# A change to a kernel

A Trainium2 kernel in Tile for eight cores. Each change is traced through the code before it is run; then its result is given, and at the end why.

## The inputs

From the reference program:

~~~python
kernel_name = 'mk_adj_resnorm_d2_adj_256_fabafa'
def setup_float32(seed: int = 0):
    np.random.seed(seed)
    _w = jnp.asarray
    def _rec_inputs():
        import jax
        import jax.numpy as jnp
        _gk = jax.random.key(0)
        x = -0.0002928 + 1 * jax.random.normal(jax.random.fold_in(_gk, 1), (16, 1024, 256), jnp.float32)
        _a = jax.random.bernoulli(jax.random.fold_in(_gk, 2), 0.03125, (1024, 1024))
        _a = jnp.logical_or(_a, jnp.swapaxes(_a, -1, -2))
        _a = jnp.logical_or(_a, jnp.eye(1024, dtype=bool))
        _af = _a.astype(jnp.float32)
        _af = _af * jax.random.uniform(jax.random.fold_in(_gk, 3), (1024, 1024), jnp.float32, 0.05, 5.06092)
        adj = _af
        return x, adj
    x, adj = _rec_inputs()
    def _L0_gnn_setup():
        import jax, jax.numpy as jnp
        import numpy as np
        HEADS = 4
        key = jax.random.key(0)
        k1, k2, k3 = jax.random.split(key, 3)
        B, N, C = (16, 1024, 256)
        x = jax.random.normal(k1, (B, N, C), dtype=jnp.float32)
        para = jnp.ones((1, C, 32, 32), dtype=jnp.float32)
        adj = jax.random.normal(k2, (N, N), dtype=jnp.float32)
        kv_w = jax.random.normal(k3, (C, 2 * C), dtype=jnp.float32) * 0.02
        return {'x': x, 'para': para, 'adj': adj, 'kv_w': kv_w}
    _L0_gnn_all = _L0_gnn_setup()
    _L0_gnn_in = {k: v for k, v in _L0_gnn_all.items() if k in ('para', 'kv_w', )}
    del _L0_gnn_all
    def _L1_gnn_setup():
        import jax, jax.numpy as jnp
        import numpy as np
        EPS = 1e-05
        def _batchnorm(x, gamma, beta):
            mu = jnp.mean(x, axis=0)
            var = jnp.var(x, axis=0)
            return (x - mu) * jax.lax.rsqrt(var + EPS) * gamma + beta
        key = jax.random.key(0)
        ks = jax.random.split(key, 4)
        b, n, d, h, o = (32, 2048, 256, 512, 256)
        features = jax.random.normal(ks[0], (b, n, d), dtype=jnp.float32)
        A = jax.random.uniform(ks[1], (n, n), dtype=jnp.float32)
        lim1 = float(np.sqrt(6.0 / (d + h)))
        W1 = jax.random.uniform(ks[2], (h, d), minval=-lim1, maxval=lim1, dtype=jnp.float32)
        b1 = jnp.zeros((h,), jnp.float32)
        lim2 = float(np.sqrt(6.0 / (h + o)))
        W2 = jax.random.uniform(ks[3], (o, h), minval=-lim2, maxval=lim2, dtype=jnp.float32)
        b2 = jnp.zeros((o,), jnp.float32)
        g1 = jnp.ones((h,), jnp.float32)
        be1 = jnp.zeros((h,), jnp.float32)
        g2 = jnp.ones((o,), jnp.float32)
        be2 = jnp.zeros((o,), jnp.float32)
        return {'features': features, 'A': A, 'W1': W1, 'b1': b1, 'g1': g1, 'be1': be1, 'W2': W2, 'b2': b2, 'g2': g2, 'be2': be2}
    _L1_gnn_all = _L1_gnn_setup()
    _L1_gnn_in = {k: v for k, v in _L1_gnn_all.items() if k in ('W1', 'b1', 'g1', 'be1', 'W2', 'b2', 'g2', 'be2', )}
    del _L1_gnn_all
    return {
        "x": x,
        "adj": adj,
        "L0_gnn_para": _L0_gnn_in["para"],
        "L0_gnn_kv_w": _L0_gnn_in["kv_w"],
        "L1_gnn_W1": _L1_gnn_in["W1"],
        "L1_gnn_b1": _L1_gnn_in["b1"],
        "L1_gnn_g1": _L1_gnn_in["g1"],
        "L1_gnn_be1": _L1_gnn_in["be1"],
        "L1_gnn_W2": _L1_gnn_in["W2"],
        "L1_gnn_b2": _L1_gnn_in["b2"],
        "L1_gnn_g2": _L1_gnn_in["g2"],
        "L1_gnn_be2": _L1_gnn_in["be2"],
    }
def setup_inputs():
    return {k: jnp.asarray(v).astype(jnp.bfloat16) for k, v in setup_float32(0).items()}
~~~

## The kernel

This version passes the check below. Parts that the changes do not touch are left out, as marked.

~~~python
from contextlib import ExitStack
import numpy as np
from concourse import dve_ops, mybir
from concourse.kernels.custom_comms.operand import DstId, remote_transfer
from concourse.libnrt import (
    TRN2_NUM_CORES_PER_NODE,
    PhysicalAddress,
    get_dma_mask_from_physical,
    logical_to_physical_core_id,
)
from concourse.masks import make_identity
NODE = TRN2_NUM_CORES_PER_NODE
BF = mybir.dt.bfloat16
F32 = mybir.dt.float32
ACT = mybir.ActivationFunctionType
ALU = mybir.AluOpType
AX = mybir.AxisListType
B = 2
N = 1024
C = 256
T = 8
H = 4
HD = 64
HID = 512
EPS = 1e-5
FMAX = 3.4028234e38
# ... lines 27 to 32 stand in the diff
    nc = tc.nc
    out = outs[0]
# ... lines 35 to 49 stand in the diff
        nc.vector.memset(eps_t[:], EPS)
        x1 = keep.tile([128, B, T, C], BF, name="x1")
        W1T = keep.tile([128, 2, HID], BF, name="W1T")
        W2T = keep.tile([128, 4, C], BF, name="W2T")
        g1 = keep.tile([128, 4], BF, name="g1")
        be1 = keep.tile([128, 4], BF, name="be1")
        g2 = keep.tile([128, 2], BF, name="g2")
        be2 = keep.tile([128, 2], BF, name="be2")
        hraw = keep.tile([128, 4, B, N], BF, name="hraw")
        st1 = keep.tile([128, 4, 2 * B, 6], F32, name="st1")
        with tc.sbuf_pool(name="early", bufs=1) as ep, tc.sbuf_pool(name="work", bufs=2) as wp:
            xs = ep.tile([128, B, T, C], BF, name="xs")
            xT = ep.tile([128, B, 2, N], BF, name="xT")
            adj = ep.tile([128, T, N], BF, name="adj")
            AT = ep.tile([128, T, N], BF, name="AT")
            para = ep.tile([128, 2, N], BF, name="para")
            kvw = ep.tile([128, 2, 2 * C], BF, name="kvw")
            kT = ep.tile([128, B, 2, N], BF, name="kT")
            qT = ep.tile([128, B, 2, N], BF, name="qT")
            va = ep.tile([128, B, T, H, HD + 1], BF, name="va")
            att = ep.tile([128, B, T, C], BF, name="att")
# ... lines 71 to 77 stand in the diff
            av = adj_d.rearrange("(t p) m -> p t m", p=128)
            for i in range(4):
                nc.sync.dma_start(out=adj[:, 2 * i : 2 * i + 2, :], in_=av[:, 2 * i : 2 * i + 2, :])
            nc.sync.dma_start_transpose(out=xT[:, 1, :, :], in_=x_d[1, :, :])
            nc.sync.dma_start(
                out=para[:], in_=ins["L0_gnn_para"].rearrange("a (k p) h w -> p (a k) (h w)", p=128)
            )
            nc.sync.dma_start(out=xs[:, 1, :, :], in_=x_d[1, :, :].rearrange("(t p) c -> p t c", p=128))
            for i in range(4):
                nc.sync.dma_start_transpose(
                    out=AT[:, :, i * 256 : (i + 1) * 256], in_=adj_d[i * 256 : (i + 1) * 256, :]
                )
            nc.sync.dma_start_transpose(out=W1T[:], in_=ins["L1_gnn_W1"][:, :])
            nc.sync.dma_start_transpose(out=W2T[:], in_=ins["L1_gnn_W2"][:, :])
            nc.sync.dma_start(out=g1[:], in_=ins["L1_gnn_g1"].rearrange("(k p) -> p k", p=128))
            nc.sync.dma_start(out=be1[:], in_=ins["L1_gnn_be1"].rearrange("(k p) -> p k", p=128))
            nc.sync.dma_start(out=g2[:], in_=ins["L1_gnn_g2"].rearrange("(k p) -> p k", p=128))
# ... lines 95 to 102 stand in the diff
            nc.gpsimd.memset(warm, 0.0)
            mhalf = ep.tile([128, T], F32, name="mhalf")
            nc.vector.memset(mhalf[:], -0.5)
            ones_f = ep.tile([128, 128], F32, name="ones_f")
            nc.gpsimd.memset(ones_f[:], 1.0)
# ... lines 108 to 120 stand in the diff
                    for k in range(2):
                        mm(
                            pc[:, t : t + 1], xT[:, b, k, t * 128 : (t + 1) * 128], invc[:, 0:1],
                            t == 0 and k == 0, t == T - 1 and k == 1,
                        )
                nc.vector.tensor_copy(cn[:, b, :], pc[:, 0:T])
                nc.vector.tensor_scalar(out=ncn[:, b, :], in0=pc[:, 0:T], scalar1=neg, scalar2=None, op0=ALU.mult)
            def q_evac(b, ct, hf, ps_ap):
                sl = slice(hf * 512, (hf + 1) * 512)
                nc.vector.custom_op(
                    dve_ops.TENSOR_MUL_SAT, out=qT[:, b, ct, sl], in0=ps_ap, in1=para[:, ct, sl], s0=FMAX, s1=0.0
                )
            def kT_mm(ps_ap, b, hp, hf):
                for k in range(2):
                    mm(ps_ap, kvw[:, k, hp * 128 : (hp + 1) * 128], xT[:, b, k, hf * 512 : (hf + 1) * 512], k == 0, k == 1)
            def v_piece(b, t2):
                ps = misc((128, 2, C))
                for i in range(2):
                    for k in range(2):
                        mm(
                            ps[:, i, :], xT[:, b, k, (2 * t2 + i) * 128 : (2 * t2 + i + 1) * 128],
                            kvw[:, k, C : 2 * C], i == 0 and k == 0, i == 1 and k == 1,
                        )
                nc.vector.tensor_copy(
                    va[:, b, 2 * t2 : 2 * t2 + 2, :, 0:HD], ps[:].rearrange("p t (h d) -> p t h d", h=H)
                )
            def kT_piece(b, hp, hf):
# ... lines 148 to 187 stand in the diff
                )
            deg = ep.tile([128, T], F32, name="deg")
            dinv = ep.tile([128, T], F32, name="dinv")
            dg = ep.tile([128, T], F32, name="dg")
            rsum = ep.tile([128, T], F32, name="rsum")
            def rowsums():
                for t in range(T):
                    junk = wp.tile([128, 128], BF, name="junk")
                    nc.vector.scalar_tensor_tensor(
                        out=junk[:], in0=adj[:, t, t * 128 : (t + 1) * 128], scalar=1.0, in1=ident[:],
                        op0=ALU.mult, op1=ALU.mult, accum_out=dg[:, t : t + 1],
                    )
                for t in range(T):
                    blk = AT[:, t, t * 128 : (t + 1) * 128]
                    nc.gpsimd.tensor_tensor(out=blk, in0=blk, in1=ident[:], op=ALU.add)
            def degrees():
                pd = misc()
                for t in range(T):
                    for k in range(T):
                        mm(pd[:, t : t + 1], adj[:, k, t * 128 : (t + 1) * 128], onec[:], t == 0 and k == 0, False)
                    for k in range(T):
                        mm(pd[:, t : t + 1], AT[:, k, t * 128 : (t + 1) * 128], onec[:], False, t == T - 1 and k == T - 1)
                    yield 400
                nc.vector.tensor_tensor(out=deg[:], in0=pd[:, 0:T], in1=dg[:], op=ALU.subtract)
                nc.gpsimd.tensor_tensor(out=dinv[:], in0=deg[:], in1=mhalf[:], op=ALU.pow)
            def drows():
                for hf in range(2):
                    pr = misc()
                    for i in range(4):
                        t = hf * 4 + i
                        dd = wp.tile([128, 128], F32, name="dd")
                        nc.vector.tensor_scalar(
                            out=dd[:], in0=ident[:], scalar1=dinv[:, t : t + 1], scalar2=None, op0=ALU.mult
                        )
                        mm(pr[:, i * 128 : (i + 1) * 128], ones_f[:], dd[:], i == 0, i == 3)
                        yield 250
                    nc.vector.tensor_copy(drow[:, hf * 512 : (hf + 1) * 512], pr[:])
            def g1_piece(ct, hf):
                ps = misc()
                for t in range(T):
                    mm(ps[:], xs[:, 1, t, ct * 128 : (ct + 1) * 128], W[1, t][:, hf * 512 : (hf + 1) * 512], t == 0, t == T - 1)
                    if t % 2 == 1:
                        yield 432
                q_evac(1, ct, hf, ps[:])
            def agg_mm(ps_ap, b, dt, nh, m0, m1):
                for mt in range(m0, m1):
                    mm(
                        ps_ap, fs[:, b, mt, dt * 128 : (dt + 1) * 128], AT[:, mt, nh * 512 : (nh + 1) * 512],
                        mt == 0, mt == T - 1,
                    )
            def agg_evac(b, dt, nh, ps_ap):
                sl = slice(nh * 512, (nh + 1) * 512)
                nc.vector.tensor_tensor(out=aggT[:, b, dt, sl], in0=ps_ap, in1=drow[:, sl], op=ALU.mult)
            def agg_piece(b, dt, nh):
                ps = misc()
                for m in range(0, T, 2):
                    agg_mm(ps[:], b, dt, nh, m, m + 2)
                    yield 432
                agg_evac(b, dt, nh, ps[:])
            def h_mm(ps_ap, b, ht, nh):
                for k in range(2):
                    mm(ps_ap, W1T[:, k, ht * 128 : (ht + 1) * 128], aggT[:, b, k, nh * 512 : (nh + 1) * 512], k == 0, k == 1)
            def h_piece(b, ht, nh):
                ps = misc()
                h_mm(ps[:], b, ht, nh)
# ... lines 253 to 417 stand in the diff
                    bg.pop(0)
                astack.close()
                ps8 = pstack.enter_context(tc.psum_pool(name="ps8", bufs=8))
# ... lines 421 to 433 stand in the diff
                        agg_evac(1, dt, nh, ag[dt, nh][:])
                for nh in range(2):
                    for ht in range(4):
                        ps = bank()
                        h_mm(ps[:], 1, ht, nh)
                        nc.vector.bn_stats(st1[:, ht, 2 + nh, :], ps[:])
                        nc.scalar.copy(out=hraw[:, ht, 1, nh * 512 : (nh + 1) * 512], in_=ps[:])
        def keep_warm(n, src):
            ps = bank()
            for i in range(n):
                nc.tensor.matmul(ps[:], lhsT=ident[:], rhs=src, start=i == 0, stop=i == n - 1)
        def exchange(st, nt, name):
            trip = keep.tile([128, nt, 3], F32, name=f"trip{name}")
            mv = keep.tile([128, nt, 2], F32, name=f"mv{name}")
            nc.gpsimd.memset(trip[:], float(B * N))
            for i in range(nt):
                nc.vector.bn_aggr(mv[:, i, :], st[:, i, :, :])
            nc.vector.tensor_copy(trip[:, :, 1], mv[:, :, 0])
            nc.vector.tensor_scalar(out=trip[:, :, 2], in0=mv[:, :, 1], scalar1=float(B * N), scalar2=None, op0=ALU.mult)
            slots = keep.tile([128, 8, nt, 3], F32, name=f"slots{name}")
            with tc.collective(replica_groups=[list(range(8))], shared_outs=[slots[:]], sems=1) as cc:
                inc = cc.remote_dma_broadcast_einops(
                    slots[:].rearrange("p r n k -> p r (n k)"), trip[:].rearrange("p n k -> p (n k)"),
                    remote_sem=cc.sems[0], repeat="R p f -> S p R f",
                )
                cc.wait_inc(cc.sems[0], inc, acquire=[slots[:]])
            gm = keep.tile([128, nt, 2], F32, name=f"gm{name}")
            for i in range(nt):
                nc.vector.bn_aggr(gm[:, i, :], slots[:, :, i, :])
            return gm
        def scale_shift(gm, g, be, nt, name):
            sd = keep.tile([128, nt], F32, name=f"sd{name}")
            nc.scalar.activation(out=sd[:], in_=gm[:, :, 1], func=ACT.Sqrt, bias=eps_t[:, 0:1])
            nc.vector.reciprocal(sd[:], sd[:])
            s = keep.tile([128, nt], F32, name=f"s{name}")
            tn = keep.tile([128, nt], F32, name=f"t{name}")
            nc.vector.tensor_tensor(out=s[:], in0=sd[:], in1=g[:], op=ALU.mult)
            nc.vector.tensor_tensor(out=tn[:], in0=gm[:, :, 0], in1=s[:], op=ALU.mult)
            nc.vector.tensor_tensor(out=tn[:], in0=tn[:], in1=be[:], op=ALU.subtract)
            return s, tn
        keep_warm(WARM1, x1[:, 0, 0:2, :].rearrange("p t c -> p (t c)"))
        gm1 = exchange(st1[:], 4, "a")
        s1, tn1 = scale_shift(gm1, g1, be1, 4, "a")
        with tc.sbuf_pool(name="late", bufs=1) as lp, tc.sbuf_pool(name="lw", bufs=4) as lw:
            npc = len(PIECES)
            off = [sum(PIECES[:i]) for i in range(npc)]
            near = [lp.tile([128, 3, PIECES[i], C], BF, name=f"near{i}") for i in range(npc)]
            far = [lp.tile([128, 4, PIECES[i], C], BF, name=f"far{i}") for i in range(npc)]
            hr = lp.tile([128, 4, B, N], BF, name="hr")
            oraw = lp.tile([128, 2, B * N], BF, name="oraw")
            yT = lp.tile([128, 2, B * N], BF, name="yT")
            fin = [lp.tile([128, PIECES[i], C], BF, name=f"fin{i}") for i in range(npc)]
# ... lines 486 to 489 left out
            nc.vector.tensor_scalar(out=t1[:], in0=tn1[:], scalar1=-1.0, scalar2=None, op0=ALU.mult)
            def relu_chunk(ch):
                sl = slice(ch * 512, (ch + 1) * 512)
                for ht in range(4):
                    if ht == 3:
                        nc.scalar.activation(
                            out=hrv[:, ht, sl], in_=hv[:, ht, sl], func=ACT.Relu, scale=s1[:, ht : ht + 1],
                            bias=t1[:, ht : ht + 1],
                        )
                    else:
                        nc.vector.tensor_scalar(
                            out=hrv[:, ht, sl], in0=hv[:, ht, sl], scalar1=s1[:, ht : ht + 1],
                            scalar2=tn1[:, ht : ht + 1], op0=ALU.mult, op1=ALU.max,
                        )
            relu_chunk(0)
            for ch in range(4):
                sl = slice(ch * 512, (ch + 1) * 512)
                if ch < 3:
                    relu_chunk(ch + 1)
                for ot in range(2):
                    ps = bank()
                    for k in range(4):
                        nc.tensor.matmul(
                            ps[:], lhsT=W2T[:, k, ot * 128 : (ot + 1) * 128], rhs=hrv[:, k, sl],
                            start=(k == 0), stop=(k == 3),
                        )
                    nc.vector.bn_stats(st2[:, ot, ch, :], ps[:])
                    nc.scalar.copy(out=oraw[:, ot, sl], in_=ps[:])
            gm2 = exchange(st2[:], 2, "b")
            s2, tn2 = scale_shift(gm2, g2, be2, 2, "b")
            x1v = x1[:].rearrange("p b t c -> p (b t) c")
            with tc.collective(
                replica_groups=[list(range(8))], shared_outs=[p[:] for p in near + far], sems=2 * npc
            ) as cc:
                for pc in range(npc):
                    sl = slice(off[pc] * 128, (off[pc] + PIECES[pc]) * 128)
                    for ot in range(2):
                        nc.vector.tensor_scalar(
                            out=yT[:, ot, sl], in0=oraw[:, ot, sl], scalar1=s2[:, ot : ot + 1],
                            scalar2=tn2[:, ot : ot + 1], op0=ALU.mult, op1=ALU.subtract,
                        )
                    for q in range(PIECES[pc] // 2):
                        ps2 = bank((128, 2, C))
                        s6 = lw.tile([128, 2, 6], F32, name="s6l")
                        mv = lw.tile([128, 2, 2], F32, name="mvl")
# ... lines 535 to 546 left out
                        for i in range(2):
                            nc.vector.bn_stats(s6[:, i, :], ps2[:, i, :])
                        for i in range(2):
                            nc.vector.bn_aggr(mv[:, i, :], s6[:, i, :])
                        sd = lw.tile([128, 2], F32, name="sdl")
                        nm = lw.tile([128, 2], F32, name="nml")
                        nc.scalar.activation(out=sd[:], in_=mv[:, :, 1], func=ACT.Sqrt, bias=eps_t[:, 0:1])
                        nc.vector.reciprocal(sd[:], sd[:])
                        nc.vector.scalar_tensor_tensor(
                            out=nm[:], in0=mv[:, :, 0], scalar=-1.0, in1=sd[:], op0=ALU.mult, op1=ALU.mult
                        )
                        for i in range(2):
                            nc.scalar.activation(
                                out=fin[pc][:, 2 * q + i, :], in_=ps2[:, i, :], func=ACT.Identity,
                                scale=sd[:, i : i + 1], bias=nm[:, i : i + 1],
                            )
                for arm in tc.SwitchCoreId([mybir.EngineType.Pool], n=2 * NODE):
                    lg = arm.logical % NODE
                    rank = lg % 8
                    if rank == 0:
                        cc.wait_entry_barrier(synchronizes=[])
                        for i in range(npc):
# ... lines 569 to 571 left out
                    dst = logical_to_physical_core_id(lg - rank, arm.node_id_4, trn_type="TRN2")
                    mask = get_dma_mask_from_physical(arm.pa.phys, dst)
                    pa = PhysicalAddress.from_phys(dst)
                    for i in range(npc):
                        cc.remote_dma_fused(
                            [
                                remote_transfer(
                                    dst_ids=[DstId(rid=pa.rid, pnc=pa.pnc)], dma_engine_mask=mask,
                                    remote_sem=cc.sems[2 * i + rank // 4].sem, src=fin[i][:],
                                    dst=near[i][:, rank - 1, :, :] if rank < 4 else far[i][:, rank - 4, :, :],
                                )
                            ]
                        )
            pid = nc.sync.partition_id()
            ov = out.rearrange("(r b) (t p) c -> p r (b t) c", p=128, r=8)
            def put(i, ranks):
                for r in ranks:
# ... lines 589 to 598 stand in the diff
    dst = logical_to_physical_core_id(lg0, arm.node_id_4, trn_type="TRN2")
    total = 0
    for r in ranks:
        src = logical_to_physical_core_id(lg0 + r, arm.node_id_4, trn_type="TRN2")
        total += bin(get_dma_mask_from_physical(src, dst)).count("1")
    return total
~~~

## The check

Each version is built for the chip and then run in the instruction-level simulator with its race detector on. The run must end, and the outputs must be finite and agree with the reference within bounds. A version can fail by a data race, a semaphore race, a deadlock, NaN or inf, wrong values, a read of memory that it has not written, or a refusal by the build. The simulator fills memory that was never written with NaN and refuses most reads of bytes that still belong to an earlier tile. Tile gives a tile its slot at its first write; tiles of one tag take their slots in the order in which the code first writes them, while other ready work may be reordered; a deadlock over slots is found when the kernel is built.

## Change 1, to the kernel above

~~~diff
--- before.py
+++ after.py
@@ -27,6 +27,7 @@
 SM_SCALE = 1.0 * (1.0 + 1e-6) / (np.sqrt(HD) + 1e-6)
 PIECES = (2, 2, 4, 4, 4)
 WARM1 = 12
+BUDGET = 520
 def input_shard_spec():
     return {"x": (("core_a", "core_b", "hbm"), None, None)}
 def kernel(tc, ins, outs):
@@ -35,15 +36,15 @@
     x_d, adj_d = ins["x"], ins["adj"]
     ET = mybir.EngineType
     with tc.sbuf_pool(name="keep", bufs=1) as keep, ExitStack() as pstack, ExitStack() as astack:
-        psx = astack.enter_context(tc.psum_pool(name="psx", bufs=2))
+        psx = astack.enter_context(tc.psum_pool(name="psx", bufs=3))
         pso = astack.enter_context(tc.psum_pool(name="pso", bufs=1))
-        psm = astack.enter_context(tc.psum_pool(name="psm", bufs=2))
+        psm = astack.enter_context(tc.psum_pool(name="psm", bufs=1))
         def misc(shape=(128, 512), dt=F32):
             return psm.tile(list(shape), dt, name="misc")
         def xtile():
             return psx.tile([128, 2, 512], F32, name="X")
-        def otile():
-            return pso.tile([128, 2, 4, 128], F32, name="O")
+        def otile(shape=(128, 512)):
+            return pso.tile(list(shape), F32, name="O")
         ident = keep.tile([128, 128], BF, name="ident")
         make_identity(nc, ident[:])
         eps_t = keep.tile([128, 1], F32, name="eps_t")
@@ -71,7 +72,7 @@
             fs = ep.tile([128, B, T, C], BF, name="fs")
             aggT = ep.tile([128, B, 2, N], BF, name="aggT")
             drow = ep.tile([128, N], F32, name="drow")
-            rec = ep.tile([128, B, 2, 2, 2, 4], F32, name="rec")
+            rec = ep.tile([128, B, 4, 2, 2, 2], F32, name="rec")
             nc.sync.dma_start_transpose(out=xT[:, 0, :, :], in_=x_d[0, :, :])
             nc.scalar.dma_start(out=kvw[:], in_=ins["L0_gnn_kv_w"].rearrange("(k p) o -> p k o", p=128))
             nc.scalar.dma_start(out=xs[:, 0, :, :], in_=x_d[0, :, :].rearrange("(t p) c -> p t c", p=128))
@@ -95,8 +96,6 @@
             nc.sync.dma_start(out=be2[:], in_=ins["L1_gnn_be2"].rearrange("(k p) -> p k", p=128))
             invc = ep.tile([128, 128], BF, name="invc")
             nc.vector.memset(invc[:], 1.0 / C)
-            invh = ep.tile([128, 128], BF, name="invh")
-            nc.vector.memset(invh[:], 0.5 / C)
             onec = ep.tile([128, 1], BF, name="onec")
             nc.vector.memset(onec[:], 1.0)
             warm = fs[:, 0, 0:2, :].rearrange("p t c -> p (t c)")
@@ -108,13 +107,13 @@
             nc.gpsimd.memset(va[:, :, :, :, HD : HD + 1], 1.0)
             cn = ep.tile([128, B, T], F32, name="cn")
             ncn = ep.tile([128, B, T], F32, name="ncn")
-            crow, W = {}, {}
+            nc1 = ep.tile([128, T], F32, name="nc1")
+            crow, chalf, W = {}, {}, {}
             def mm(out_ap, lhsT, rhs, start, stop):
                 nc.tensor.matmul(out_ap, lhsT=lhsT, rhs=rhs, start=start, stop=stop)
-            def rowmean(ps, b, w):
-                for hf in range(2):
-                    for k in range(2):
-                        mm(ps[:, hf, :], w[:], xT[:, b, k, hf * 512 : (hf + 1) * 512], k == 0, k == 1)
+            def rowmean(ps_ap, b, hf):
+                for k in range(2):
+                    mm(ps_ap, invc[:], xT[:, b, k, hf * 512 : (hf + 1) * 512], k == 0, k == 1)
             def colmean(b, neg):
                 pc = misc()
                 for t in range(T):
@@ -148,40 +147,47 @@
                 ps = misc()
                 kT_mm(ps[:], b, hp, hf)
                 nc.vector.tensor_copy(kT[:, b, hp, hf * 512 : (hf + 1) * 512], ps[:])
-            def w0_tile(t, abs_on_act):
-                sg = wp.tile([128, N], BF, name="sg")
-                u = wp.tile([128, N], F32, name="u")
+            def u0_abs(t):
+                u = wp.tile([128, N], F32, name="u", bufs=3)
+                nc.scalar.activation(out=u[:], in_=crow0, func=ACT.Abs, bias=ncn[:, 0, t : t + 1])
+                return u, -1.0, 0.0
+            def u0_min(t):
+                u = wp.tile([128, N], F32, name="u", bufs=3)
+                nc.vector.scalar_tensor_tensor(
+                    out=u[:], in0=crow0, scalar=cn[:, 0, t : t + 1], in1=chalf[0][:], op0=ALU.min, op1=ALU.subtract
+                )
+                return u, 2.0, ncn[:, 0, t : t + 1]
+            def w0_sig(u, sc, bias):
+                sg = wp.tile([128, N], BF, name="sg", bufs=3)
+                nc.scalar.activation(out=sg[:], in_=u[:], func=ACT.Sigmoid, scale=sc, bias=bias)
+                return sg
+            def w0_mult(t, sg, eng):
                 W[0, t] = wp.tile([128, N], BF, name="W", bufs=9)
-                if abs_on_act:
-                    nc.scalar.activation(out=u[:], in_=crow[0][:], func=ACT.Abs, bias=ncn[:, 0, t : t + 1])
-                    nc.scalar.activation(out=sg[:], in_=u[:], func=ACT.Sigmoid, scale=-1.0)
-                else:
-                    nc.vector.scalar_tensor_tensor(
-                        out=u[:], in0=crow[0][:], scalar=cn[:, 0, t : t + 1],
-                        in1=chalf0[:].rearrange("p h n -> p (h n)"), op0=ALU.min, op1=ALU.subtract,
-                    )
-                    nc.scalar.activation(out=sg[:], in_=u[:], func=ACT.Sigmoid, scale=2.0, bias=ncn[:, 0, t : t + 1])
-                nc.vector.tensor_tensor(out=W[0, t][:], in0=sg[:], in1=adj[:, t, :], op=ALU.mult)
+                eng.tensor_tensor(out=W[0, t][:], in0=sg[:], in1=adj[:, t, :], op=ALU.mult)
             U1 = {}
-            def u1_tile(t, on_pool):
-                if on_pool:
-                    u = wp.tile([128, N], F32, name="up")
+            def u1_tile(t, how):
+                if how == "pool":
+                    u = wp.tile([128, N], F32, name="up", bufs=1)
                     nc.gpsimd.tensor_scalar(
                         out=u[:], in0=crow[1][:], scalar1=cn[:, 1, t : t + 1], scalar2=2.0, op0=ALU.min, op1=ALU.mult
                     )
                     nc.gpsimd.tensor_tensor(out=u[:], in0=u[:], in1=crow[1][:], op=ALU.subtract)
-                    U1[t] = (u, 0.5)
+                    U1[t] = (u, 0.5, ncn[:, 1, t : t + 1])
+                elif how == "act":
+                    u = wp.tile([128, N], F32, name="u", bufs=3)
+                    nc.scalar.activation(out=u[:], in_=crow[1][:], func=ACT.Abs, bias=nc1[:, t : t + 1])
+                    U1[t] = (u, -0.5, 0.0)
                 else:
-                    u = wp.tile([128, N], F32, name="u")
+                    u = wp.tile([128, N], F32, name="u", bufs=3)
                     nc.vector.scalar_tensor_tensor(
-                        out=u[:], in0=crow[1][:], scalar=cn[:, 1, t : t + 1], in1=chalf1[:],
+                        out=u[:], in0=crow[1][:], scalar=cn[:, 1, t : t + 1], in1=chalf[1][:],
                         op0=ALU.min, op1=ALU.subtract,
                     )
-                    U1[t] = (u, 1.0)
+                    U1[t] = (u, 1.0, ncn[:, 1, t : t + 1])
             def w1_tile(t):
-                u, sc = U1[t]
+                u, sc, bias = U1[t]
                 th = wp.tile([128, N], F32, name="th")
-                nc.scalar.activation(out=th[:], in_=u[:], func=ACT.Tanh, scale=sc, bias=ncn[:, 1, t : t + 1])
+                nc.scalar.activation(out=th[:], in_=u[:], func=ACT.Tanh, scale=sc, bias=bias)
                 W[1, t] = wp.tile([128, N], BF, name="W", bufs=9)
                 nc.vector.scalar_tensor_tensor(
                     out=W[1, t][:], in0=th[:], scalar=1.0, in1=adj[:, t, :], op0=ALU.add, op1=ALU.mult
@@ -253,165 +259,209 @@
                 nc.vector.bn_stats(st1[:, ht, b * 2 + nh, :], ps[:])
                 nc.vector.tensor_copy(hraw[:, ht, b, nh * 512 : (nh + 1) * 512], ps[:])
                 yield 432
-            def ln1(b, nh, last):
-                ts4 = slice(nh * 4, nh * 4 + 4)
-                eng = nc.vector
-                eng.tensor_tensor(out=att[:, b, ts4, :], in0=att[:, b, ts4, :], in1=xs[:, b, ts4, :], op=ALU.add)
-                s6 = wp.tile([128, 4, 6], F32, name="s6")
-                mv = wp.tile([128, 4, 2], F32, name="mv")
-                for i in range(4):
-                    nc.vector.bn_stats(s6[:, i, :], att[:, b, nh * 4 + i, :])
-                for i in range(4):
+            def ln1(b, nq, last):
+                ts2 = slice(nq * 2, nq * 2 + 2)
+                nc.vector.tensor_tensor(out=att[:, b, ts2, :], in0=att[:, b, ts2, :], in1=xs[:, b, ts2, :], op=ALU.add)
+                s6 = wp.tile([128, 2, 6], F32, name="s6")
+                mv = wp.tile([128, 2, 2], F32, name="mv")
+                for i in range(2):
+                    nc.vector.bn_stats(s6[:, i, :], att[:, b, nq * 2 + i, :])
+                for i in range(2):
                     nc.vector.bn_aggr(mv[:, i, :], s6[:, i, :])
-                rs = wp.tile([128, 4], F32, name="rs")
+                rs = wp.tile([128, 2], F32, name="rs")
                 if last:
                     nc.scalar.activation(out=rs[:], in_=mv[:, :, 1], func=ACT.Sqrt, bias=eps_t[:, 0:1])
                     nc.vector.reciprocal(rs[:], rs[:])
                 else:
-                    ve = wp.tile([128, 4], F32, name="ve")
-                    nc.vector.tensor_scalar(out=ve[:], in0=mv[:, :, 1], scalar1=EPS, scalar2=None, op0=ALU.add)
-                    nc.gpsimd.tensor_tensor(out=rs[:], in0=ve[:], in1=mhalf[:, 0:4], op=ALU.pow)
-                rd = wp.tile([128, 4], F32, name="rd")
-                nc.vector.tensor_tensor(out=rd[:], in0=rs[:], in1=dinv[:, ts4], op=ALU.mult)
-                for dst, sc, e in ((fs, rd, nc.vector), (x1, rs, nc.vector if last else nc.gpsimd)):
-                    for i in range(4):
-                        t = nh * 4 + i
+                    ve = wp.tile([128, 2], F32, name="ve")
+                    nc.gpsimd.tensor_scalar(out=ve[:], in0=mv[:, :, 1], scalar1=EPS, scalar2=None, op0=ALU.add)
+                    nc.gpsimd.tensor_tensor(out=rs[:], in0=ve[:], in1=mhalf[:, 0:2], op=ALU.pow)
+                rd = wp.tile([128, 2], F32, name="rd")
+                e0 = nc.vector if last else nc.gpsimd
+                e0.tensor_tensor(out=rd[:], in0=rs[:], in1=dinv[:, ts2], op=ALU.mult)
+                for dst, sc, e in ((fs, rd, nc.vector), (x1, rs, e0)):
+                    for i in range(2):
+                        t = nq * 2 + i
                         e.tensor_scalar(
                             out=dst[:, b, t, :], in0=att[:, b, t, :], scalar1=mv[:, i, 0:1], scalar2=sc[:, i : i + 1],
                             op0=ALU.subtract, op1=ALU.mult,
                         )
-            units = [(b, nh, hp, mt) for b in range(B) for nh in range(2) for hp in range(2) for mt in range(T)]
+            groups = [(b, 2 * h2 + i, hp) for b in range(B) for h2 in range(2) for hp in range(2) for i in range(2)]
+            units = [g + (mp,) for g in groups for mp in range(4)]
             NU = len(units)
             Xs, Ps, Os = {}, {}, {}
             def S(u):
-                b, nh, hp, mt = units[u]
+                b, nq, hp, mp = units[u]
                 Xs[u] = xtile()
-                for j in range(2):
-                    pj = slice(j * 64, (j + 1) * 64)
-                    mm(
-                        Xs[u][:, j, :], kT[pj, b, hp, mt * 128 : (mt + 1) * 128],
-                        qT[pj, b, hp, nh * 512 : (nh + 1) * 512], True, True,
-                    )
+                for i in range(2):
+                    mt = 2 * mp + i
+                    for j in range(2):
+                        pj = slice(j * 64, (j + 1) * 64)
+                        mm(
+                            Xs[u][:, j, i * 256 : (i + 1) * 256], kT[pj, b, hp, mt * 128 : (mt + 1) * 128],
+                            qT[pj, b, hp, nq * 256 : (nq + 1) * 256], True, True,
+                        )
             def EXP(u):
-                Ps[u] = wp.tile([128, 2, 512], BF, name="P", bufs=5)
+                Ps[u] = wp.tile([128, 2, 512], BF, name="P", bufs=6)
                 nc.scalar.activation(
                     out=Ps[u][:], in_=Xs.pop(u)[:], func=ACT.Exp, scale=SM_SCALE * (2.0 if units[u][0] == 0 else 1.0)
                 )
             def PV(u):
-                b, nh, hp, mt = units[u]
-                if mt == 0:
-                    Os[0] = otile()
+                b, nq, hp, mp = units[u]
+                if mp == 0:
+                    Os[0] = otile((128, 2, 2, HD + 1))
                 o, P = Os[0], Ps.pop(u)
-                for j in range(2):
-                    for nt in range(4):
-                        mm(
-                            o[:, j, nt, 0 : HD + 1], P[:, j, nt * 128 : (nt + 1) * 128], va[:, b, mt, 2 * hp + j, :],
-                            mt == 0 and nt == 0, mt == T - 1 and nt == 3,
-                        )
-                if mt == T - 1:
-                    r = rec[:, b, nh, hp, :, :]
+                for i in range(2):
+                    for j in range(2):
+                        for nt in range(2):
+                            mm(
+                                o[:, j, nt, :], P[:, j, i * 256 + nt * 128 : i * 256 + (nt + 1) * 128],
+                                va[:, b, 2 * mp + i, 2 * hp + j, :],
+                                mp == 0 and i == 0 and j == 0 and nt == 0, mp == 3 and i == 1 and j == 1 and nt == 1,
+                            )
+                if mp == 3:
+                    r = rec[:, b, nq, hp, :, :]
                     nc.vector.reciprocal(r, o[:, :, :, HD])
                     nc.vector.tensor_tensor(
-                        out=att[:, b, nh * 4 : nh * 4 + 4, hp * 128 : (hp + 1) * 128].rearrange(
+                        out=att[:, b, nq * 2 : nq * 2 + 2, hp * 128 : (hp + 1) * 128].rearrange(
                             "p t (j d) -> p j t d", j=2
                         ),
-                        in0=o[:, :, :, 0:HD], in1=r.unsqueeze(3).broadcast_to([128, 2, 4, HD]), op=ALU.mult,
+                        in0=o[:, :, :, 0:HD], in1=r.unsqueeze(3).broadcast_to([128, 2, 2, HD]), op=ALU.mult,
                     )
-                    if hp == 1 and (b, nh) != (1, 1):
-                        ln1(b, nh, last=False)
+                    if hp == 1 and (b, nq) != (1, 3):
+                        ln1(b, nq, last=False)
             def once(f, *a):
                 def g():
                     cost = f(*a)
-                    yield cost or 450
+                    yield cost or 526
                 return g()
-            with tc.manual_schedule(engines={ET.PE, ET.Activation}):
+            chalf[0] = wp.tile([128, N], F32, name="chalf", bufs=1)
+            ABS0, POOL0, ORDER0 = (0, 3, 6), (1, 4), (0, 2, 3, 1, 5, 6, 4, 7)
+            with tc.manual_schedule(engines={ET.PE, ET.Activation, ET.DVE}):
                 wps = misc()
                 for i in range(8):
                     mm(wps[:], warm[:, 0:128], warm, i == 0, i == 7)
                 colmean(0, -1.0)
                 c0 = xtile()
-                rowmean(c0, 0, invc)
-                crow[0] = wp.tile([128, N], F32, name="crow")
-                nc.scalar.copy(out=crow[0][:, 0:512], in_=c0[:, 0, :])
-                nc.vector.tensor_copy(crow[0][:, 512:1024], c0[:, 1, :])
-                chalf0 = xtile()
-                rowmean(chalf0, 0, invh)
-                for t in range(T):
-                    w0_tile(t, abs_on_act=t in (0, 3, 6))
-                ko = [xtile() for _ in range(1)]
                 for hf in range(2):
-                    kT_mm(ko[0][:, hf, :], 0, 0, hf)
-                nc.vector.tensor_copy(kT[:, 0, 0, :], ko[0][:].rearrange("p h n -> p (h n)"))
-                gm_ = [misc() for _ in range(2)]
-                go = otile()
-                acc = {(0, 0): gm_[0][:], (0, 1): gm_[1][:]}
+                    rowmean(c0[:, hf, :], 0, hf)
+                crow0 = c0[:].rearrange("p h n -> p (h n)")
+                k0 = xtile()
                 for hf in range(2):
-                    acc[1, hf] = go[:, hf, :, :].rearrange("p a b -> p (a b)")
-                for t in range(T):
+                    kT_mm(k0[:, hf, :], 0, 0, hf)
+                u, sg = {}, {}
+                u[0] = u0_abs(0)
+                nc.vector.tensor_scalar(out=chalf[0][:], in0=crow0, scalar1=0.5, scalar2=None, op0=ALU.mult)
+                u[1] = u0_min(1)
+                sg[0] = w0_sig(*u[0])
+                sg[1] = w0_sig(*u[1])
+                u[2] = u0_min(2)
+                w0_mult(0, sg[0], nc.vector)
+                w0_mult(1, sg[1], nc.gpsimd)
+                sg[2] = w0_sig(*u[2])
+                u[3] = u0_abs(3)
+                u[4] = u0_min(4)
+                nc.vector.tensor_copy(kT[:, 0, 0, :], k0[:].rearrange("p h n -> p (h n)"))
+                w0_mult(2, sg[2], nc.vector)
+                sg[3] = w0_sig(*u[3])
+                sg[4] = w0_sig(*u[4])
+                u[5] = u0_min(5)
+                w0_mult(3, sg[3], nc.vector)
+                w0_mult(4, sg[4], nc.gpsimd)
+                sg[5] = w0_sig(*u[5])
+                u[6] = u0_abs(6)
+                u[7] = u0_min(7)
+                w0_mult(5, sg[5], nc.vector)
+                sg[6] = w0_sig(*u[6])
+                sg[7] = w0_sig(*u[7])
+                w0_mult(6, sg[6], nc.vector)
+                w0_mult(7, sg[7], nc.vector)
+                acc = [xtile() for _ in range(2)]
+                cm1 = [otile(), None]
+                for i, t in enumerate(ORDER0):
                     for ct in range(2):
                         for hf in range(2):
                             mm(
-                                acc[ct, hf], xs[:, 0, t, ct * 128 : (ct + 1) * 128],
-                                W[0, t][:, hf * 512 : (hf + 1) * 512], t == 0, t == T - 1,
+                                acc[ct][:, hf, :], xs[:, 0, t, ct * 128 : (ct + 1) * 128],
+                                W[0, t][:, hf * 512 : (hf + 1) * 512], i == 0, i == T - 1,
                             )
-                    if t == 3:
-                        k1_ = xtile()
+                    if i == 5:
+                        cm1[1] = misc()
                         for hf in range(2):
-                            kT_mm(k1_[:, hf, :], 0, 1, hf)
-                        nc.vector.tensor_copy(kT[:, 0, 1, :], k1_[:].rearrange("p h n -> p (h n)"))
-                    if t == 6:
-                        c1 = xtile()
-                        rowmean(c1, 1, invc)
-                        crow[1] = wp.tile([128, N], F32, name="crow")
-                        nc.scalar.copy(out=crow[1][:], in_=c1[:].rearrange("p h n -> p (h n)"))
-                q_evac(0, 0, 0, acc[0, 0])
-                q_evac(0, 0, 1, acc[0, 1])
-                q_evac(0, 1, 0, acc[1, 0])
-                q_evac(0, 1, 1, acc[1, 1])
+                            rowmean(cm1[hf][:], 1, hf)
+                crow[1] = wp.tile([128, N], F32, name="crow", bufs=1)
+                q_evac(0, 0, 0, acc[0][:, 0, :])
+                q_evac(0, 0, 1, acc[0][:, 1, :])
+                nc.vector.tensor_copy(crow[1][:, 512:1024], cm1[1][:])
+                q_evac(0, 1, 0, acc[1][:, 0, :])
+                q_evac(0, 1, 1, acc[1][:, 1, :])
+                nc.vector.tensor_copy(crow[1][:, 0:512], cm1[0][:])
                 S(0)
                 S(1)
-                colmean(1, -0.5)
-                chalf1 = wp.tile([128, N], F32, name="chalf", bufs=1)
-                nc.vector.tensor_scalar(out=chalf1[:], in0=crow[1][:], scalar1=0.5, scalar2=None, op0=ALU.mult)
-                rowsums()
+            with tc.manual_schedule(engines={ET.PE, ET.Activation}):
                 bg = []
                 for t2 in range(4):
-                    bg.append((0, 2 * t2, once(v_piece, 0, t2)))
-                bg.append((4, 13, degrees()))
+                    bg.append((0, 2 * (t2 // 2), once(v_piece, 0, t2)))
+                for hf in range(2):
+                    bg.append((0, 4, once(kT_piece, 0, 1, hf)))
+                def mean1():
+                    colmean(1, -0.5)
+                    nc.vector.tensor_scalar(out=nc1[:], in0=cn[:, 1, :], scalar1=-1.0, scalar2=None, op0=ALU.mult)
+                    chalf[1] = wp.tile([128, N], F32, name="chalf", bufs=1)
+                    nc.vector.tensor_scalar(out=chalf[1][:], in0=crow[1][:], scalar1=0.5, scalar2=None, op0=ALU.mult)
+                bg.append((0, 4, once(mean1)))
+                bg.append((6, 12, degrees()))
                 for hf in range(2):
                     bg.append((0, 29, once(kT_piece, 1, 0, hf)))
+                bg.append((12, 18, drows()))
                 for t2 in range(4):
                     bg.append((0, 29, once(v_piece, 1, t2)))
                 for hf in range(2):
                     bg.append((10, 29, once(kT_piece, 1, 1, hf)))
-                bg.append((16, 29, drows()))
-                for hf in range(2):
-                    bg.append((22, 29, g1_piece(0, hf)))
-                for hf in range(2):
-                    bg.append((22, 37, g1_piece(1, hf)))
+                bg.append((24, 29, g1_piece(0, 0)))
+                bg.append((24, 36, g1_piece(1, 0)))
+                bg.append((24, 44, g1_piece(0, 1)))
+                bg.append((24, 52, g1_piece(1, 1)))
                 for nh in range(2):
                     for dt in range(2):
-                        bg.append((39, NU, agg_piece(0, dt, nh)))
+                        bg.append((40, NU, agg_piece(0, dt, nh)))
                     for ht in range(4):
-                        bg.append((39, NU, h_piece(0, ht, nh)))
+                        bg.append((40, NU, h_piece(0, ht, nh)))
                 budget = 0.0
-                for u in range(NU + 1):
-                    if u < NU:
-                        EXP(u)
-                    if u + 2 < NU:
-                        S(u + 2)
-                    if u <= 14 and u % 2 == 0:
-                        u1_tile(u // 2, on_pool=(u // 2) in (2, 5))
-                    if 4 <= u <= 18 and u % 2 == 0:
-                        w1_tile((u - 4) // 2)
-                    budget = min(budget + 430, 900)
-                    while bg and (bg[0][1] <= u or (budget > 0 and bg[0][0] <= u)):
+                def pull(u, add):
+                    nonlocal budget
+                    budget = min(budget + add, 1200)
+                    forced = False
+                    while bg and (bg[0][1] <= u or (budget > 0 and bg[0][0] <= u and not forced)):
                         try:
                             budget -= next(bg[0][2])
                         except StopIteration:
                             bg.pop(0)
-                    if u >= 1:
+                            forced = True
+                how1 = ("act", "dve", "pool", "dve", "act", "dve", "pool", "dve")
+                rowsums()
+                for u in range(0, NU + 2, 2):
+                    if u == 2:
+                        u1_tile(2, "pool")
+                    if u < NU:
+                        EXP(u)
+                        EXP(u + 1)
+                    if u + 2 < NU:
+                        S(u + 2)
+                        S(u + 3)
+                    if 4 <= u <= 18:
+                        t = (u - 4) // 2
+                        if how1[t] != "pool":
+                            u1_tile(t, how1[t])
+                        elif t == 6:
+                            u1_tile(t, "pool")
+                    if 6 <= u <= 20:
+                        w1_tile((u - 6) // 2)
+                    pull(u, BUDGET)
+                    if u >= 2:
+                        PV(u - 2)
                         PV(u - 1)
+                    pull(u, BUDGET)
                 while bg:
                     for _ in bg[0][2]:
                         pass
@@ -421,13 +471,13 @@
                 def bank(shape=(128, 512)):
                     return ps8.tile(list(shape), F32, name="bank")
                 ag = {(dt, nh): bank() for nh in range(2) for dt in range(2)}
-                for mt in range(4):
+                for mt in range(6):
                     for nh in range(2):
                         for dt in range(2):
                             agg_mm(ag[dt, nh][:], 1, dt, nh, mt, mt + 1)
-                ln1(1, 1, last=True)
+                ln1(1, 3, last=True)
                 for nh in range(2):
-                    for mt in range(4, T):
+                    for mt in range(6, T):
                         for dt in range(2):
                             agg_mm(ag[dt, nh][:], 1, dt, nh, mt, mt + 1)
                     for dt in range(2):
@@ -589,10 +639,15 @@
                     src = fin[i][:] if r == 0 else near[i][:, r - 1, :, :] if r < 4 else far[i][:, r - 4, :, :]
                     nc.sync.dma_start(out=ov[:, r, off[i] : off[i] + PIECES[i], :], in_=src)
             with tc.If(pid == 0), tc.manual_schedule(engines={ET.SP}):
-                for i in range(npc):
-                    put(i, range(0, 4))
-                    if i > 0:
-                        put(i - 1, range(4, 8))
+                put(0, [0])
+                put(1, [0])
+                put(0, range(1, 4))
+                put(1, range(1, 4))
+                put(0, range(4, 8))
+                for i in range(2, npc):
+                    put(i, [0])
+                    put(i - 1, range(4, 8))
+                    put(i, range(1, 4))
                 put(npc - 1, range(4, 8))
 def recv_total(arm, ranks):
     lg0 = arm.logical % NODE - arm.logical % 8
~~~

### Trace

1. Hunks, in order.
   - `BUDGET = 520` is added.
   - Pools: psx goes 2→3 buffers, psm 2→1, and `otile` takes a shape, default (128, 512).
   - `rec` is reshaped to [128, B, 4, 2, 2, 2].
   - `invh` is removed.
   - `nc1` [128, T] and `chalf` are added. `rowmean` now takes one half.
   - `w0_tile` is split into `u0_abs`, `u0_min`, `w0_sig` and `w0_mult`. `u` and `sg` get 3 buffers, `up` gets 1.
   - `u1_tile` gains an "act" form that reads `nc1`. `w1_tile` takes its bias from `U1`.
   - `ln1` works on two row tiles, with more steps on Pool.
   - The attention units cover 256 queries × two key tiles.
   - The prologue is rewritten, with DVE also on manual schedule.
   - The background list gains `mean1`, and `pull` replaces the inline loop.
   - The tail aggregation splits at 6 and calls `ln1(1, 3, ...)`. The output `put` calls are reordered.

2. PSUM space. X is [128, 2, 512] F32, two banks, times 3 gives 6. O is one bank: 512 floats, or 2·2·65 = 260 floats. misc is one bank. The total is 8 of 8 banks, so it fits.

3. X slots in the prologue. The first writes run c0, k0, acc[0], acc[1], S(0), S(1). The fourth needs a release from c0 or k0. The last c0 reader is `u[7] = u0_min(7)` and the k0 reader is `tensor_copy(kT[:, 0, 0, :], ...)`; both stand before the acc matmuls. S(0) and S(1) need what remains of c0/k0 and then an acc tile, whose `q_evac` calls stand earlier. In the loop, EXP(u) and EXP(u+1) precede S(u+2) and S(u+3), so two X tiles are freed before two are taken. No slot cycle appears.

4. `u` and `sg` with three slots, in written order. u[3] takes u[0]'s slot after sg[0]; u[4] follows sg[1]; u[5] follows sg[2]; u[6] and u[7] follow sg[3] and sg[4]. If the `sg` slots come free in written order, sg[3] needs `w0_mult(0, ...)`, sg[4] needs the Pool multiply 1, sg[5] needs 2, sg[6] needs 3, sg[7] needs the Pool multiply 4. Each of these stands earlier, so the waits all point backwards.

5. Operands in the prologue. `u0_min` has one PSUM tensor (`crow0`) and SBUF `chalf[0]`. The Trainium skill's PSUM page allows VectorE at most one tensor input from PSUM, so this is legal. The Pool multiply reads `sg` and `adj`, both SBUF. ACT and DVE both read c0's banks; the Tile layer orders two engines on the same bank within a tensor, in program order, so no collision follows.

6. Arithmetic for batch 0. `u0_min` gives sigmoid(2·min − crow − cn) = sigmoid(−|crow − cn|), and `u0_abs` gives the same. For batch 1, ncn is −0.5·cn and nc1 is its product with −1.0 on `cn`, so the three forms agree under tanh. The values are right provided `cn[:, 1, :]`, `nc1` and `chalf[1]` hold data.

7. Who writes those three, and when? The old line `colmean(1, -0.5)` after `S(1)` is deleted. The only remaining call is inside `mean1`, which also holds the only write of `nc1` and the write of `chalf[1]`. `mean1` is entered as `bg.append((0, 4, once(mean1)))`, the seventh item, after four v_pieces (deadlines 0, 0, 2, 2) and two kT_pieces (deadline 4). Is it run before the first `u1_tile`?

8. Trip u = 0. `pull(0, 520)`: budget 520. v0 runs and yields 526, leaving −6. Its deadline 0 ≤ 0 admits the next turn, which ends v0 and sets `forced`. v1 has deadline 0, so it runs, leaving −532, and is popped. v2 has deadline 2 > 0 and the budget is negative, so the loop stops. The second `pull(0, 520)` gives −12; nothing runs. `mean1` has not run.

9. Trip u = 2. The first statement is `if u == 2: u1_tile(2, "pool")`. It issues `nc.gpsimd.tensor_scalar(... in0=crow[1][:], scalar1=cn[:, 1, t : t + 1] ...)` with t = 2. `crow[1]` was written by two copies in the prologue. `cn[:, 1, 2:3]` has been written by nothing: `colmean(0, -1.0)` wrote only `cn[:, 0, :]`. The later write in `mean1` becomes a write after this read in program order, so no dependency can bring the data forward.

10. Could the later trips still rescue the other names? At u = 2 the pulls give: 508, v2 runs (−18), v3 by deadline 2 (−544); then −24 and nothing runs. At u = 4, before `pull(4, BUDGET)`, `t = 0` has `how1[0] = "act"`, so `u1_tile(0, "act")` reads `bias=nc1[:, t : t + 1]`. `mean1`, with deadline 4, is pulled only afterwards in that same trip. `nc1` as a whole has then never been written, so it has not even received a slot at a first write. Both reads come from Python call order and hold on every schedule.

11. Would a larger budget alter this? `forced` blocks unforced items once one piece has finished in a pull. With ample budget, the four pulls of u = 0 and u = 2 finish v0 and v1, then v2, then v3, then one kT_piece. `mean1` still lies beyond. The finding does not hinge on the constant.

12. Remaining places, briefly.
    - PV's accumulation starts once per O tile with 260 floats in one bank; the first matmul clears the bank's bits, and later disjoint columns overwrite and then add. That agrees with the skill's rule that a matmul without the clearing flag overwrites where the bit is clear.
    - In S, the four regions of an X tile each start and stop in one matmul, so a second clear in a bank loses no open sum.
    - `rec[:, b, nq, hp]` is [128, 2, 2, 2], matching `o[:, :, :, HD]`.
    - misc with one slot: the background pieces run one at a time and each evacuates before the next.
    - `kT_piece(0, 1, hf)`, deadline 4, is issued before S(8), the first unit with hp = 1.
    - The final `ln1(1, 3)` covers row tiles 6 and 7, matching the split at 6.
    - The `put` order covers all pieces and ranks. No fault is found in these.

13. Weighing. The certain fault is that batch 1's column means are consumed before `mean1` is issued: first `cn[:, 1, 2:3]` on Pool, then the wholly unwritten `nc1` on ACT. Ordering cannot repair it, and there is no race, since a tracked write follows the reads. NaN would be the consequence if the partly written `cn` were simply read as filled, but the root is a read of never-written memory, and `nc1` has no write at all before its read. The forecast is a failure by reading unwritten memory, with NaN as the nearer alternative label.

Verdict before the run: it reads memory that it has not written, or goes out of bounds (chance of passing: 3 in 100).

### Result

The version read memory that it had not written, or went out of bounds.

~~~text
concourse.bass_interp.WorkerFailure: Worker process crashed during simulation: 1 (exit code 1), 2 (exit code 1), 3 (exit code 1), 4 (exit code 1), 5 (exit code 1), 6 (exit code 1), 7 (exit code 1), 8 (exit code 1)
Worker 1 raised RuntimeError: Attempt to read data for sbuf tensor cn_172 (id: 35) accessed memory that's uninitialized
(The other workers' errors are in this exception's `raised`, and on stderr.)
~~~

## Trying a fix

Steps 7 to 10 already found this fault. The message's `cn_172` is the tile `cn`, whose slice `cn[:, 1, 2:3]` the Pool form reads at u = 2 before `mean1` fills it. The repair tried issues `mean1` in trip 0, which also covers `nc1` and `chalf[1]`.

~~~diff
--- before.py
+++ after.py
@@ -410,5 +410,5 @@
                     chalf[1] = wp.tile([128, N], F32, name="chalf", bufs=1)
                     nc.vector.tensor_scalar(out=chalf[1][:], in0=crow[1][:], scalar1=0.5, scalar2=None, op0=ALU.mult)
-                bg.append((0, 4, once(mean1)))
+                bg.insert(0, (0, 0, once(mean1)))
                 bg.append((6, 12, degrees()))
                 for hf in range(2):
~~~

At the head with deadline 0, `mean1` runs in the first pull of trip 0, before all three forms of `u1_tile`. The debt after trip 4 stays -562. Counting on, `g1_piece(0, 0)` ends in the first pull of u = 28, just before `S(32)` at u = 30. The single misc slot is released by DVE copies. A hidden fault remains possible, for instance in `S`, which now starts two groups per bank, but none is found in the recount. Chance of passing: 84 in 100.

The patched version passed the check.

The pass confirms that issuing `mean1` in trip 0 cures the fault; the run does not test the count for `S(32)` on its own, and the patched version was not run on a chip. The patch keeps the whole change except the place of `mean1`, now ahead of every `v_piece` on the tensor engine. Queueing it behind the first two with deadline 0 would also precede the read at u = 2.

## Why change 1 failed

The deciding rule is Tile's: it derives dependencies from program order, so a read issued before a write cannot wait for it. Before the change, `colmean(1, -0.5)` stood in straight-line code ahead of the unit loop and protected every later read.

A chip would be harmed too (not run): Pool would take whatever bytes were there and spoil that tile's weights.

The trace in hindsight. The forecast was right. Steps 7 to 9 decided it.

Step 11 holds: with ample budget the first pull finishes v0 and v1 by deadline 0; the second, v2; the two at u = 2, v3 and one kT_piece. Only the two pulls of u = 0 precede the read at u = 2; all four precede the read of `nc1` at u = 4.

Step 12 has a false shape: "`rec[:, b, nq, hp]` is [128, 2, 2, 2]". `rec` is [128, B, 4, 2, 2, 2], so fixing `b`, `nq` and `hp` leaves [128, 2, 2], which is the shape of `o[:, :, :, HD]`. The two do match, and the verdict does not rest on it.

Step 10's unwritten `nc1` stands in the code but is met later, so the first result does not show it. The patched version issues its write in trip 0 as well.

To carry over. When a write moves from straight-line code into a deadline-driven background queue, run the queue by hand up to the first trip that reads each buffer, and note whether the pull stands before or after that read within the trip.
